# Haar-domain attention gated by a two-pass top-2 expert mixture

A Trainium2 kernel in raw Bass, and a series of changes to it. Each change is traced through the code, then its result is given.

The kernel normalizes 4096 tokens in four groups of eight 128-token tiles, picks two of eight experts per token, and scatters the rows with GpSimd into expert-ordered DRAM buffers. Two expert passes then take 39 tiles each through rings of eight row buffers: SP loads rows, TensorE transposes them and runs both layers, ScalarE copies and applies `Relu`, VectorE combines, and GpSimd scatters the result. Eight attention steps of four tiles run beside this: `BEFORE` of them before the first pass, those up to `BETWEEN` between the passes, and the rest in the tail. The tail applies `Silu` to the expert output `z`, and `gate_step` multiplies it by the attention result `s` and adds `x`. Each engine runs its own instruction stream, and counting semaphores alone order the streams against each other.

## The inputs

The reference program's inputs, by name, type and shape:

~~~text
L0_attn_query: float32 [16, 256, 128]
L0_attn_W_qkv: float32 [384, 128]
L0_attn_b_qkv: float32 [384]
L0_attn_W_out: float32 [128, 128]
L0_attn_b_out: float32 [128]
L0_attn_weight_q: float32 [16, 3, 8]
L0_attn_weight_v: float32 [16, 3, 8]
L0_ffn_gate_W: float32 [128, 8]
L0_ffn_gate_b: float32 [8]
L0_ffn_W1: float32 [8, 128, 256]
L0_ffn_b1: float32 [8, 256]
L0_ffn_W2: float32 [8, 256, 128]
L0_ffn_b2: float32 [8, 128]
L0_ffn_ln_gamma: float32 [128]
L0_ffn_ln_beta: float32 [128]
~~~

## The kernel

This version passes the check below. Parts that the changes do not touch are left out, as marked.

~~~python
from contextlib import ExitStack
import numpy as np
import concourse.bass as bass
from concourse import mybir
F32 = mybir.dt.float32
BF16 = mybir.dt.bfloat16
I32 = mybir.dt.int32
U32 = mybir.dt.uint32
ALU = mybir.AluOpType
ACT = mybir.ActivationFunctionType
AX_X = mybir.AxisListType.X
P = 128
E = 8
H = 256
TOKENS = 16 * 256
TILES = TOKENS // P
GT = 8
GROUPS = TILES // GT
ST = 4
STEPS = TILES // ST
K = 2
REG = TOKENS + P
ROWS = (E + 1) * REG
EXPERT_TILES = TILES - 1 + E
RING = 8
NORM_V = (5, 2, 2, 2)
BEFORE = 3
BETWEEN = 5
WARM = (14, 4, 0)
POOL_GATES = (1,5)
GATE_FROM = 6
LN_GROUPS = ((0, 1), (1, 2), (2, GROUPS))
PAIR = 2
TABLE = 48
W1_COLS = H + 2
ROW1 = P + 4
ROW2 = 2 * P + 2
NOWHERE = 1.0e6
EPS = 1e-5
C1 = 0.7071067811865476
# ... lines 41 to 54 left out
LEVELS = ((0, 16), (16, 32), (32, 64), (64, 128))
def consts():
    pad1 = np.zeros((P, ROW1), np.float32)
    pad1[:, P] = pad1[:, P + 3] = NOWHERE
    pad2 = np.zeros((P, ROW2), np.float32)
    pad2[:, 2 * P + 1] = NOWHERE
    p, t = np.arange(P), np.arange(TILES)
    line = np.concatenate([np.arange(E), np.tile(np.arange(E) * REG, K),
                           np.tril(np.ones((E, E))).ravel(), np.arange(EXPERT_TILES)]).astype(np.float32)
    square = {"identity": np.eye(P), "haar": haar_matrix(), "before": np.triu(np.ones((P, P)), 1),
              "tok": t[None, :] * P + p[:, None], "lines": np.tile(line, (P, 1))}
    return {"consts": np.concatenate([np.asarray(v, np.float32) for v in square.values()], axis=1),
            "haar_t": np.ascontiguousarray(haar_matrix().T), "pad1": pad1, "pad2": pad2}
def build(nc, io, out):
    ctx = ExitStack()
    with ctx:
        def sb(name, shape, dt=F32):
            return ctx.enter_context(nc.sbuf_tensor(name, shape, dt))
        def sem(name):
            return ctx.enter_context(nc.semaphore(name))
        rows1_dram = nc.dram_tensor("rows1", [ROWS, ROW1], F32).ap()
        rows2_dram = nc.dram_tensor("rows2", [ROWS, ROW2], F32).ap()
        z_dram = nc.dram_tensor("z_by_token", [TOKENS, P], F32).ap()
        b2_dram = nc.dram_tensor("b2_parts", [3, E, P], BF16).ap()
        wq, wv, wo = (sb(n, [P, P]) for n in ("wq", "wv", "wo"))
        vectors_bc = sb("vectors_bc", [P, 3 * P])
        bo_bc, gamma_bc, beta_bc = (vectors_bc[:, n * P:(n + 1) * P] for n in range(3))
        gw = sb("gw", [P, E])
        gb_bc = sb("gb_bc", [P, E])
        att_cols = sb("att_cols", [P, 8])
        att_scale = sb("att_scale", [P, 6])
        haar_t = sb("haar_t_sb", [P, P])
        before = sb("before_sb", [P, P], BF16)
        ones = sb("ones", [P, P], BF16)
        LINE = E + K * E + E * E + EXPERT_TILES
        consts_sb = sb("consts_sb", [P, 3 * P + TILES + LINE])
        ident, haar, before_f = (consts_sb[:, n * P:(n + 1) * P] for n in range(3))
# ... lines 92 to 157 left out
        bank = [ctx.enter_context(nc.psum_tensor(f"bank{i}", [P, 512], F32)) for i in range(8)]
# ... lines 159 to 232 left out
        passes = [Pass(0), Pass(1)]
        def tail_order():
            gated_steps = 0
            for n in range(BETWEEN, STEPS + 1):
                yield "attention", n
                while n >= GATE_FROM and gated_steps < min(2 * (n - GATE_FROM + 1), n):
                    yield "gate", gated_steps
                    gated_steps += 1
            for n in range(gated_steps, STEPS):
                yield "gate", n
# ... lines 243 to 248 left out
        z_v = z_dram.rearrange("(t p) d -> p t d", p=P)
        def cols(ap, t, n=1):
            return ap[:, t * P:(t + n) * P]
        def by_tile(ap, n):
            return ap.rearrange("p (t c) -> p t c", t=n)
        def entries(eng, table, k, first, n):
            top = (E - 1) if table is table_expert else E * REG
            width = E if table is pad_at else TABLE
            _, values = nc.values_load_multi_w_load_instructions(
                table[0:1, bass.ds(first + k * width, n)], engines=[eng.engine], min_val=0, max_val=top,
                skip_runtime_bounds_check_because="VectorE clamps every entry to this range")
            return values
        def fill(eng, k, dst, pad, done):
            for at in entries(eng, pad_at, k, 0, E):
                eng.dma_start(dst[bass.ds(at, P), :], pad[:, :]).then_inc(done, 16)
        def tiles(eng, first, end, step, table=None, k=0, ahead=0):
            def turn(t0, i, n):
                loaded = []
                def entry(j):
                    if not loaded:
                        loaded.extend(entries(eng, table, k, t0 + ahead, n))
                    return loaded[j]
                for j in range(n):
                    step(t0 + j, i + (first + j) // RING, (first + j) % RING, lambda j=j: entry(j))
            loops = (end - first) // RING
            with eng.Fori(0, loops) as i:
                turn(i * RING + first, i, RING)
            rest = first + loops * RING
            if rest < end:
                turn(rest, loops, end - rest)
        def gate_step(eng, n):
            eng.wait_ge(silu_done, n + 1)
            eng.wait_ge(s_sbuf, n + 1)
            eng.tensor_tensor(cols(z, n * ST, ST), cols(z, n * ST, ST), cols(s, n * ST, ST), ALU.mult)\
                .then_inc(gated[n], 1)
            eng.wait_ge(gated[n], 1)
            eng.tensor_tensor(cols(z, n * ST, ST), cols(z, n * ST, ST), cols(x, n * ST, ST), ALU.add)\
                .then_inc(gated[n], 1)
        block = ctx.enter_context(nc.Block())
        @block.sync
        def _(sp):
            for u in range(2):
                sp.dma_start(by_tile(cols(x, u * ST, ST), ST), query_v[:, u * ST:(u + 1) * ST, :]).then_inc(x_in[u], 16)
            for g in range(1, GROUPS):
                sp.dma_start(by_tile(cols(x, g * GT, GT), GT), query_v[:, g * GT:(g + 1) * GT, :])\
                    .then_inc(x_in[g + 1], 16)
# ... lines 295 to 297 left out
            for dst, src in loads:
                sp.dma_start(dst, src).then_inc(att_in, 16)
            sp.dma_start(b2_row[:, :], io["b2"]).then_inc(b_in, 16)
            late = [(w2[:, :].rearrange("p (e c d) -> p e c d", e=E, c=2),
                     io["w2"].rearrange("e (c p) d -> p e c d", p=P)),
# ... lines 303 to 313 left out
            sp.wait_ge(b_stored, 48)
            sp.wait_ge(zeroed, 1)
            sp.dma_start(b2[0:3, :], b2_dram.rearrange("k e n -> k (e n)")).then_inc(b_loaded, 16)
            sp.wait_ge(pads_known, 1)
            fill(sp, 0, rows1_dram, pad1, pads1)
            fill(sp, 1, rows2_dram, pad2, pads2)
            for ps in passes:
                src, width = (rows1_dram, ROW1) if ps.k == 0 else (rows2_dram, ROW2)
                def load_rows(t, turn, j, row):
                    sp.dma_start(row_in[j][:, 0:width], src[bass.ds(row, P), :]).then_inc(ps.rows_in[j], 16)
                sp.wait_ge(table_done, ps.k + 1)
# ... lines 325 to 329 left out
                else:
                    for j in range(RING):
                        sp.wait_ge(passes[0].sent[j], 16 * len(range(j, EXPERT_TILES, RING)))
                    sp.wait_ge(pads2, 16 * (E + 1))
                    sp.wait_ge(passes[0].row_read, EXPERT_TILES)
                for t, row in enumerate(first):
                    load_rows(t, 0, t, row)
                def step(t, turn, j, row):
                    row = row()
                    sp.wait_ge(ps.row_read, t - RING + 1)
                    load_rows(t, turn, j, row)
                tiles(sp, RING, EXPERT_TILES, step, table_row, ps.k)
            for j in range(RING):
                sp.wait_ge(passes[1].sent[j], 16 * len(range(j, EXPERT_TILES, RING)))
            for n in range(STEPS):
                sp.dma_start(by_tile(cols(z, n * ST, ST), ST), z_v[:, n * ST:(n + 1) * ST, :]).then_inc(z_in[n], 16)
            for n in range(STEPS):
                sp.wait_ge(gated[n], 2)
                sp.dma_start(out_v[:, n * ST:(n + 1) * ST, :], by_tile(cols(z, n * ST, ST), ST))\
                    .then_inc(out_stored, 16)
            sp.wait_ge(out_stored, 16 * STEPS)
        @block.gpsimd
        def _(pool):
            pool.memset(b2[:, :].bitcast(I32), 0).then_inc(zeroed, 1)
            pool.memset(ones[:, :], 1.0).then_inc(zeroed, 1)
            pool.memset(eps_col[:, :], EPS).then_inc(zeroed, 1)
            for g in range(GROUPS):
                pool.wait_ge(meta_done, g + 1)
                for t in range(GT):
                    pool.indirect_dma_start(
                        out=rows1_dram[:, :], out_offset=bass.IndirectOffsetOnAxis(ap=slot1[g][:, t:t + 1], axis=0),
                        in_=rows[g][:, t, :], in_offset=None,
                        bounds_check=ROWS - 1, oob_is_err=False).then_inc(sent[g], 16)
            for ps in passes:
                dst, width, last = (rows2_dram, ROW2, ROWS - 1) if ps.k == 0 else (z_dram, P, TOKENS - 1)
                def step(t, turn, j, _):
                    pool.wait_ge(ps.row_done, t + 1)
                    pool.sem_inc(ps.scattering, 1)
                    pool.indirect_dma_start(
                        out=dst[:, :], out_offset=bass.IndirectOffsetOnAxis(ap=place[j][:, 0:1], axis=0),
                        in_=row_out[j][:, 0:width], in_offset=None,
                        bounds_check=last, oob_is_err=False).then_inc(ps.sent[j], 16)
                tiles(pool, 0, EXPERT_TILES, step)
            for n in POOL_GATES:
                gate_step(pool, n)
        @block.tensor
        def _(pe):
            def transposes(g):
                for u in range(2):
                    if g > u:
                        pe.wait_ge(hx_sbuf, g - (g - 1 - u) % 2)
                    for t in range(ST):
                        at = ST * u + t
                        if at < NORM_V[g]:
                            pe.wait_ge(xn_done, sum(NORM_V[:g]) + at + 1)
                        else:
                            pe.wait_ge(xn_act, GT * g + at + 1 - sum(NORM_V[:g + 1]))
                        mm = pe.transpose(cols(ps_x[u], t), rows[g][:, ST * u + t, 0:P], ident[:, :])
                    mm.then_inc(xt_psum, 1)
            def gate(g):
                if g:
                    pe.wait_ge(logits_sbuf, g)
                for u in range(2):
                    pe.wait_ge(xt_sbuf, 2 * g + u + 1)
                    for t in range(ST):
                        at = (ST * u + t) * E
                        mm = pe.matmul(ps_lg[:, at:at + E], cols(xt[u], t), gw[:, :], start=True, stop=True)
                mm.then_inc(logits_psum, 1)
            def haar_coefs(n):
                if n < GROUPS:
                    pe.wait_ge(xt_sbuf, 2 * n + n % 2 + 1)
                if n >= 2:
                    pe.wait_ge(hx_sbuf, n - 1)
                for t in range(ST):
                    at = ST * n + t
                    mm = pe.matmul(cols(ps_x[n % 2], t), rows[at // GT][:, at % GT, 0:P], haar[:, :],
                                   start=True, stop=True)
                mm.then_inc(hx_psum, 1)
            def ranks(g):
                pe.wait_ge(onehot_done, g + 1)
                if g:
                    pe.wait_ge(carry_done, g)
                    pe.wait_ge(places_done, g)
                oh = onehot[:, :, :, :].rearrange("p t k e -> p t (k e)")
                n = K * E
                for t in range(GT):
                    pe.matmul(ps_rk[:, GT * n:GT * n + n], ones[:, :], oh[:, t, :], start=(t == 0), stop=(t == GT - 1))
                mm = pe.matmul(ps_rk[:, 0:GT * n], before[:, :], oh.rearrange("p t n -> p (t n)"),
                               start=True, stop=False, skip_group_check=True)
                for t in range(GT - 1):
                    later = GT - 1 - t
                    mm = pe.matmul(ps_rk[:, (t + 1) * n:GT * n].rearrange("p (t n) -> p t n", t=later), ones[:, :],
                                   oh[:, t:t + 1, :].to_broadcast([P, later, n]), start=False,
                                   stop=(t == GT - 2), skip_group_check=True)
                mm.then_inc(rank_psum, 1)
            def q_of(n):
                if n:
                    pe.wait_ge(qw_done, n)
                pe.wait_ge(hx_sbuf, n + 1)
                pe.matmul(ps_q[:, :], wq[:, :], hx[n][:, :], start=True, stop=True).then_inc(q_psum, 1)
            def v_of(n):
                if n:
                    pe.wait_ge(prod_done, n)
                pe.matmul(ps_v[:, :], wv[:, :], hx[n][:, :], start=True, stop=True).then_inc(v_psum, 1)
            def y_of(n):
                pe.wait_ge(prod_done, n + 1)
                if n:
                    pe.wait_ge(y_sbuf, n)
                for t in range(ST):
                    mm = pe.matmul(cols(ps_y, t), cols(prod[n % 2], t), wo[:, :], start=True, stop=True)
                mm.then_inc(y_psum, 1)
            def s_of(n):
                pe.wait_ge(y_sbuf, n + 1)
                if n:
                    pe.wait_ge(s_sbuf, n)
                pe.matmul(ps_s[:, :], haar_t[:, :], y_sb[n % 2][:, :], start=True, stop=True).then_inc(s_psum, 1)
            def attention(n):
                if n < STEPS:
                    q_of(n)
                if n:
                    y_of(n - 1)
                if n < STEPS:
                    v_of(n)
                if n:
                    s_of(n - 1)
                if n + GROUPS < STEPS:
                    haar_coefs(n + GROUPS)
            def keep_warm(n):
                for _ in range(n):
                    pe.matmul(ps_s[:, :], ones[:, :], ones[:, None, :].to_broadcast([P, 4, P]), start=True, stop=True)
            pe.wait_ge(zeroed, 3)
            keep_warm(WARM[0])
            pe.wait_ge(const_in, 16)
            pe.wait_ge(gate_in, 16)
            for g in range(GROUPS):
                transposes(g)
                if g in (1, 2):
                    keep_warm(WARM[g])
                gate(g)
                haar_coefs(g)
                if g == 0:
                    pe.wait_ge(set_up, 1)
                ranks(g)
            pe.wait_ge(att_in, 16 * 6)
            for n in range(BEFORE):
                attention(n)
            pe.wait_ge(b_loaded, 16)
            pe.wait_ge(late_in, 16 * 5)
            pe.wait_ge(prod_done, BEFORE)
            pe.wait_ge(hx_sbuf, min(BEFORE + GROUPS, STEPS))
            for ps in passes:
                def turn_rows(turn, j):
                    pe.wait_ge(ps.rows_in[j], 16 * (turn + 1))
                    pe.transpose(ps_t[j % 2][:, 0:P], row_in[j][:, 0:P], ident[:, :]).then_inc(ps.et_psum, 1)
                def layer1(t, j):
                    pe.wait_ge(ps.et_sbuf, t + 1)
                    for c in range(2):
                        mm = pe.matmul(cols(ps_h[j % 2], c), cols(w1[j % 4], c), et[j % 2][:, :], start=True, stop=True)
                    mm.then_inc(ps.hid_psum, 1)
                def layer2(t, j, expert, fresh=False):
                    pe.wait_ge(ps.hid_sbuf, t + 1)
                    if not fresh:
                        pe.wait_ge(ps.o_read, t - 1)
                    o = ps_o[j % 2][:, 0:P]
                    for c in range(2):
                        pe.matmul(o, cols(hid[j % 2], c), w2[:, bass.ds(expert * 2 * P + c * P, P)],
                                  start=(c == 0), stop=False)
                    pe.matmul(o, ones[:, :], b2[:, bass.ds(expert * P, P)],
                              start=False, stop=True).then_inc(ps.o_psum, 1)
                if ps.k == 1:
                    pe.wait_ge(passes[0].o_read, EXPERT_TILES)
                    for n in range(BEFORE, BETWEEN):
                        attention(n)
                    pe.wait_ge(prod_done, BETWEEN)
                    pe.wait_ge(hx_sbuf, min(BETWEEN + GROUPS, STEPS))
                pe.wait_ge(table_done, ps.k + 1)
                first = entries(pe, table_expert, ps.k, 0, 4)
                turn_rows(0, 0)
                turn_rows(0, 1)
                layer1(0, 0)
                turn_rows(0, 2)
                for t in range(1, 3):
                    layer1(t, t)
                    turn_rows(0, t + 2)
                    layer2(t - 1, t - 1, first[t - 1], fresh=True)
                def step(t, turn, j, expert, ahead=True):
                    layer1(t, j)
                    if ahead:
                        turn_rows(turn + (j + 2) // RING, (j + 2) % RING)
                    layer2(t - 1, (j - 1) % RING, expert())
                last = EXPERT_TILES - 2 - (EXPERT_TILES - 2 - 3) % RING
                tiles(pe, 3, last, step, table_expert, ps.k, ahead=-1)
                left = entries(pe, table_expert, ps.k, last - 1, EXPERT_TILES - last + 1)
                for n, t in enumerate(range(last, EXPERT_TILES)):
                    step(t, t // RING, t % RING, lambda n=n: left[n], ahead=t + 2 < EXPERT_TILES)
                t = EXPERT_TILES - 1
                layer2(t, t % RING, left[-1])
            pe.wait_ge(passes[1].o_read, EXPERT_TILES)
            for n in range(BETWEEN, STEPS + 1):
                attention(n)
        @block.scalar
        def _(act):
            act.dma_start(consts_sb[:, :], io["consts"]).then_inc(const_in, 16)
            act.dma_start(gw[:, :], io["gate_w"]).then_inc(gate_in, 16)
            act.dma_start(gb_bc[:, :], io["gate_b"].rearrange("(a n) -> a n", a=1).to_broadcast([P, E]))\
                .then_inc(gate_bias_in, 16)
            act.wait_ge(zeroed, 3)
            act.activation(warm[:, :], eps_col[:, 0:1], ACT.Sqrt)
            def deviations(n):
                act.wait_ge(moments_done, LN_GROUPS[n][1])
                t = slice(GT * LN_GROUPS[n][0], GT * LN_GROUPS[n][1])
                act.activation(dev[:, t], moments[:, t, 1], ACT.Sqrt, bias=eps_col[:, 0:1]).then_inc(dev_done, 1)
            def normalize(g):
                act.wait_ge(shift_done, [first < g + 1 for first, _ in LN_GROUPS].count(True))
                for t in range(NORM_V[g], GT):
                    at = GT * g + t
                    act.activation(rows[g][:, t, 0:P], cols(x, at), ACT.Identity,
                                   bias=shift[:, at:at + 1], scale=rstd[:, at:at + 1]).then_inc(xn_act, 1)
            def xt_copy(g):
                for u in range(2):
                    act.wait_ge(xt_psum, 2 * g + u + 1)
                    if g:
                        act.wait_ge(logits_psum, g)
                    act.activation(xt[u][:, :], ps_x[u][:, :], ACT.Copy).then_inc(xt_sbuf, 1)
            def hx_copy(n):
                act.wait_ge(hx_psum, n + 1)
                act.activation(hx[n][:, :], ps_x[n % 2][:, :], ACT.Copy).then_inc(hx_sbuf, 1)
            def exps(g):
                act.wait_ge(shifted_done, g + 1)
                if g:
                    act.wait_ge(weight1_done, 2 * g)
                act.activation(expd[:, :, :], shifted[:, :, :], ACT.Exp).then_inc(exp_done, 1)
            def qw_of(n):
                act.wait_ge(q_psum, n + 1)
                if n >= 2:
                    act.wait_ge(prod_done, n - 1)
                src, dst = by_tile(ps_q[:, :], ST), by_tile(qw[n % 2][:, :], ST)
                for k, (a, b) in enumerate(LEVELS):
# ... lines 568 to 570 left out
                    elif k < 3:
                        ins = act.activation(dst[:, :, a:b], src[:, :, a:b], ACT.Copy, scale=att_scale[:, 2 + k:3 + k])
                    else:
                        ins = act.activation(dst[:, :, a:b], src[:, :, a:b], ACT.Copy)
                ins.then_inc(qw_done, 1)
            def y_copy(n):
                act.wait_ge(y_psum, n + 1)
                if n >= 2:
                    act.wait_ge(s_psum, n - 1)
                act.activation(y_sb[n % 2][:, :], ps_y[:, :], ACT.Copy).then_inc(y_sbuf, 1)
            def attention(n):
                if n < STEPS:
                    qw_of(n)
                if n:
                    y_copy(n - 1)
                if n + GROUPS < STEPS:
                    hx_copy(n + GROUPS)
            deviations(0)
            normalize(0)
            xt_copy(0)
            deviations(1)
            act.activation(warm[:, :], eps_col[:, 0:1], ACT.Exp)
            hx_copy(0)
            normalize(1)
            exps(0)
            xt_copy(1)
            deviations(2)
            act.activation(warm[:, :], eps_col[:, 0:1], ACT.Exp)
            for g in range(2, GROUPS):
                normalize(g)
                hx_copy(g - 1)
                exps(g - 1)
                xt_copy(g)
            hx_copy(GROUPS - 1)
            exps(GROUPS - 1)
            act.wait_ge(set_up, 4)
            for n in range(BEFORE):
                attention(n)
            act.wait_ge(late_in, 16 * 5)
            act.wait_ge(table_done, 1)
            for ps in passes:
                def turned(t, j, expert):
                    act.activation(w1[j % 4][:, :], w1_all[:, bass.ds(expert * W1_COLS, W1_COLS)], ACT.Copy)
                    act.wait_ge(ps.et_psum, t + 1)
                    act.activation(et[j % 2][:, :], ps_t[j % 2][:, 0:P], ACT.Copy).then_inc(ps.et_sbuf, 1)
                def relu(t, j, fresh=False):
                    act.wait_ge(ps.hid_psum, t + 1)
                    if not fresh:
                        act.wait_ge(ps.o_psum, t - 1)
                    for c in range(2):
                        ins = act.activation(cols(hid[j % 2], c), cols(ps_h[j % 2], c), ACT.Relu,
                                             bias=w1[j % 4][:, H + c:H + c + 1])
                    ins.then_inc(ps.hid_sbuf, 1)
                def deviation(t, j, fresh=False):
                    act.wait_ge(ps.moments, t + 1)
                    if not fresh:
                        act.wait_ge(ps.rstd, t - 1)
                    act.activation(std2[j % 2][:, :], mv2[j % 2][:, 1:2], ACT.Sqrt, bias=eps_col[:, 0:1])\
                        .then_inc(ps.std, 1)
                if ps.k == 1:
                    for n in range(BEFORE, BETWEEN):
                        attention(n)
                    act.wait_ge(table_done, 2)
                    act.activation(std2[0][:, :], eps_col[:, 0:1], ACT.Sqrt)
                first = entries(act, table_expert, ps.k, 0, 6)
                turned(0, 0, first[0])
                turned(1, 1, first[1])
                for t in range(4):
                    relu(t, t, fresh=t < 2)
                    turned(t + 2, t + 2, first[t + 2])
                    if ps.k == 1 and t >= 2:
                        deviation(t - 2, t - 2, fresh=True)
                def step(t, turn, j, expert):
                    relu(t, j)
                    if expert is not None:
                        turned(t + 2, (j + 2) % RING, expert())
                    if ps.k == 1:
                        deviation(t - 2, (j - 2) % RING)
                tiles(act, 4, EXPERT_TILES - 2, step, table_expert, ps.k, ahead=2)
                for t in range(EXPERT_TILES - 2, EXPERT_TILES):
                    step(t, t // RING, t % RING, None)
                if ps.k == 1:
                    for t in range(EXPERT_TILES - 2, EXPERT_TILES):
                        deviation(t, t % RING)
            act.activation(warm[:, :], eps_col[:, 0:1], ACT.Silu)
            for what, n in tail_order():
                if what == "attention":
                    attention(n)
                else:
                    act.wait_ge(z_in[n], 16)
                    act.activation(cols(z, n * ST, ST), cols(z, n * ST, ST), ACT.Silu).then_inc(silu_done, 1)
        @block.vector
        def _(dve):
            def moments_of(g):
                dve.wait_ge(x_in[g + 1 if g else 0], 16)
                for t in range(GT * g, GT * g + GT):
                    if t == ST:
                        dve.wait_ge(x_in[1], 16)
                    ins = dve.bn_stats(stats[:, t, :], cols(x, t))
                ins.then_inc(stats_done, 1)
                dve.wait_ge(stats_done, g + 1)
                for t in range(GT * g, GT * g + GT):
                    ins = dve.bn_aggr(moments[:, t, :], stats[:, t, :])
                ins.then_inc(moments_done, 1)
            def rstd_of(n):
                t = slice(GT * LN_GROUPS[n][0], GT * LN_GROUPS[n][1])
                dve.wait_ge(dev_done, n + 1)
                dve.reciprocal(rstd[:, t], dev[:, t]).then_inc(rstd_done, 1)
                dve.wait_ge(rstd_done, n + 1)
                dve.scalar_tensor_tensor(shift[:, t], moments[:, t, 0], -1.0, rstd[:, t], ALU.mult, ALU.mult)\
                    .then_inc(shift_done, 1)
            def normalize(g):
                for t in range(NORM_V[g]):
                    at = GT * g + t
                    dve.tensor_scalar(rows[g][:, t, 0:P], cols(x, at), moments[:, at, 0:1],
                                      rstd[:, at:at + 1], ALU.subtract, ALU.mult).then_inc(xn_done, 1)
            def route(g):
                dve.wait_ge(logits_psum, g + 1)
                dve.tensor_tensor(logits[:, :, :], ps_lg[:, 0:GT * E].rearrange("p (t e) -> p t e", t=GT),
                                  gb_bc[:, None, :].to_broadcast([P, GT, E]), ALU.add).then_inc(logits_sbuf, 1)
                dve.wait_ge(logits_sbuf, g + 1)
                for t in range(GT):
                    ins = dve.max(top[:, t, :], logits[:, t, :])
                ins.then_inc(top_done, 1)
                dve.wait_ge(top_done, g + 1)
                for t in range(GT):
                    ins = dve.max_index(top_at[:, t, :], top[:, t, :], logits[:, t, :])
                ins.then_inc(top_at_done, 1)
                dve.tensor_tensor(shifted[:, :, 0:E], logits[:, :, :], top[:, :, 0:1].to_broadcast([P, GT, E]),
                                  ALU.subtract)
                dve.tensor_tensor(shifted[:, :, E], top[:, :, 1], top[:, :, 0], ALU.subtract)\
                    .then_inc(shifted_done, 1)
                dve.wait_ge(top_at_done, g + 1)
                if g:
                    dve.wait_ge(rank_psum, g)
                dve.tensor_tensor(onehot[:, :, :, :],
                                  iota_e[:, None, None, :].to_broadcast([P, GT, K, E]),
                                  top_at[:, :, 0:K][:, :, :, None].to_broadcast([P, GT, K, E]), ALU.is_equal)\
                    .then_inc(onehot_done, 1)
            def weights(g):
                dve.wait_ge(exp_done, g + 1)
                dve.tensor_reduce(total[:, :], expd[:, :, 0:E], AX_X, ALU.add).then_inc(total_done, 1)
                dve.wait_ge(total_done, g + 1)
                dve.reciprocal(rows[g][:, :, P + 1], total[:, :]).then_inc(weight1_done, 1)
                dve.wait_ge(weight1_done, 2 * g + 1)
                dve.tensor_tensor(rows[g][:, :, P + 2], expd[:, :, E], rows[g][:, :, P + 1], ALU.mult)\
                    .then_inc(weight1_done, 1)
            def place_rows(g):
                dve.wait_ge(rank_psum, g + 1)
                n = K * E
                dve.tensor_tensor(places[:, :, :], ps_rk[:, 0:GT * n].rearrange("p (t n) -> p t n", t=GT),
                                  carry[:, None, :].to_broadcast([P, GT, n]), ALU.add).then_inc(places_done, 1)
                dve.wait_ge(places_done, g + 1)
                dve.tensor_tensor(carry[:, :], carry[:, :], ps_rk[:, GT * n:GT * n + n], ALU.add)\
                    .then_inc(carry_done, 1)
                dve.tensor_tensor(chosen[:, :, :, :], places[:, :, :].rearrange("p t (k e) -> p t k e", k=K),
                                  onehot[:, :, :, :], ALU.mult).then_inc(chosen_done, 1)
                dve.wait_ge(chosen_done, g + 1)
                dve.tensor_reduce(slots[:, :, :], chosen[:, :, :, :], AX_X, ALU.add).then_inc(slots_done, 1)
                dve.tensor_copy(rows[g][:, :, P + 3], tok[:, g * GT:(g + 1) * GT])
                dve.wait_ge(slots_done, g + 1)
                dve.tensor_copy(rows[g][:, :, P], slots[:, :, 1])
                dve.tensor_copy(slot1[g][:, :], slots[:, :, 0]).then_inc(meta_done, 1)
            def attention(n):
                if n < STEPS:
                    dve.wait_ge(v_psum, n + 1)
                    dve.wait_ge(qw_done, n + 1)
                    if n >= 2:
                        dve.wait_ge(y_psum, n - 1)
                    v, q, o = (by_tile(a[:, :], ST) for a in (ps_v, qw[n % 2], prod[n % 2]))
                    b = LEVELS[0][1]
                    dve.scalar_tensor_tensor(o[:, :, 0:b], v[:, :, 0:b], att_scale[:, 1:2], q[:, :, 0:b],
                                             ALU.add, ALU.mult)
                    dve.tensor_tensor(o[:, :, b:P], v[:, :, b:P], q[:, :, b:P], ALU.mult).then_inc(prod_done, 1)
                if n:
                    dve.wait_ge(s_psum, n)
                    dve.tensor_tensor(by_tile(cols(s, (n - 1) * ST, ST), ST), by_tile(ps_s[:, :], ST),
                                      bo_bc[:, None, :].to_broadcast([P, ST, P]), ALU.add).then_inc(s_sbuf, 1)
            table_steps = [0]
            def table_next(ins):
                table_steps[0] += 1
                ins.then_inc(table_step, 1)
                dve.wait_ge(table_step, table_steps[0])
            def pad_places():
                dve.wait_ge(carry_done, GROUPS)
                dve.tensor_copy(pad_at[0:1, :], carry[0:1, :]).then_inc(pads_known, 1)
            def tile_counts():
                table_next(dve.tensor_tensor(counts[:, :], carry[0:1, :], region[0:1, :], ALU.subtract))
                table_next(dve.tensor_scalar(counts_i[:, :], counts[:, :], float(P - 1), None, ALU.add))
                table_next(dve.tensor_scalar(counts_i[:, :], counts_i[:, :], 7, None, ALU.logical_shift_right))
                table_next(dve.tensor_copy(n_tiles[:, :], counts_i[:, :]))
                for k in range(K):
                    nt = n_tiles[:, k * E:(k + 1) * E]
                    table_next(dve.tensor_tensor(tri[:, k, :, :], tril[0:1, :].rearrange("a (i j) -> a i j", i=E),
                                                 nt[:, None, :].to_broadcast([1, E, E]), ALU.mult))
                    table_next(dve.tensor_reduce(ends[:, k, :], tri[:, k, :, :], AX_X, ALU.add))
# ... lines 767 to 782 left out
            def set_up_attention():
                dve.wait_ge(att_in, 16 * 6)
                dve.tensor_tensor(att_scale[:, 2:5], att_cols[:, 2:5], att_cols[:, 5:8], ALU.mult).then_inc(set_up, 1)
                dve.tensor_scalar(att_scale[:, 1:2], att_cols[:, 1:2], 8 * C1 ** 3, None, ALU.mult)\
                    .then_inc(set_up, 1)
                dve.wait_ge(set_up, 3)
                dve.scalar_tensor_tensor(att_scale[:, 0:1], att_cols[:, 0:1], 8 * C1 ** 3, att_scale[:, 2:3],
                                         ALU.mult, ALU.mult).then_inc(set_up, 1)
            moments_of(0)
            rstd_of(0)
            normalize(0)
            dve.wait_ge(const_in, 16)
            dve.tensor_copy(before[:, :], before_f[:, :])
            dve.tensor_copy(carry[:, :], region).then_inc(set_up, 1)
            moments_of(1)
            rstd_of(1)
            normalize(1)
            dve.wait_ge(gate_bias_in, 16)
            route(0)
            moments_of(2)
            weights(0)
            place_rows(0)
            moments_of(3)
            rstd_of(2)
            for g in range(2, GROUPS):
                normalize(g)
            route(1)
            weights(1)
            place_rows(1)
            set_up_attention()
            dve.wait_ge(b_in, 16)
            dve.tensor_copy(b2_part[:, 0, :], b2_row[:, :]).then_inc(b_parts, 1)
            dve.wait_ge(b_parts, 1)
            dve.tensor_tensor(b2_rest[:, 0, :], b2_row[:, :], b2_part[:, 0, :], ALU.subtract).then_inc(b_parts, 1)
            dve.wait_ge(b_parts, 2)
            dve.tensor_copy(b2_part[:, 1, :], b2_rest[:, 0, :]).then_inc(b_parts, 1)
# ... lines 819 to 834 left out
            ps = passes[0]
            def step1(t, turn, j, _=None, fresh=False):
                a, b = row_in[j], row_out[j]
                if not fresh:
                    dve.wait_ge(ps.sent[j], 16 * turn)
                dve.wait_ge(ps.o_psum, t + 1)
                dve.tensor_copy(place[j][:, :], a[:, P:P + 1])
                eo = ps_o[j % 2][:, 0:P]
                dve.scalar_tensor_tensor(b[:, 0:P], eo, 0.5, a[:, 0:P], ALU.mult, ALU.add)
                dve.scalar_tensor_tensor(b[:, P:2 * P], eo, a[:, P + 1:P + 2], a[:, 0:P], ALU.mult, ALU.add)\
                    .then_inc(ps.o_read, 1)
                dve.tensor_copy(b[:, 2 * P:2 * P + 2], a[:, P + 2:P + 4]).then_inc(ps.row_read, 1)
# ... lines 847 to 852 left out
            def mix(t, j):
                c = j % 2
                dve.wait_ge(ps2.o_psum, t + 1)
                dve.scalar_tensor_tensor(res[c][:, :], ps_o[c][:, 0:P], row_in[j][:, 2 * P:2 * P + 1],
                                         row_in[j][:, P:2 * P], ALU.mult, ALU.add).then_inc(ps2.o_read, 1)
            def statistics(t, j):
                dve.wait_ge(ps2.o_read, t + 1)
                dve.bn_stats(st2[j % 2][:, :], res[j % 2][:, :]).then_inc(ps2.stats, 1)
            def spread(t, j):
                dve.bn_aggr(mv2[j % 2][:, :], st2[j % 2][:, :]).then_inc(ps2.moments, 1)
            def centre(t, j):
                dve.wait_ge(ps2.moments, t + 1)
                dve.scalar_tensor_tensor(cent[j % 4][:, :], res[j % 2][:, :], mv2[j % 2][:, 0:1], gamma_bc[:, :],
                                         ALU.subtract, ALU.mult).then_inc(ps2.cent, 1)
            def invert(t, j):
                dve.wait_ge(ps2.std, t + 1)
                dve.reciprocal(rstd2[j % 2][:, :], std2[j % 2][:, :]).then_inc(ps2.rstd, 1)
            def finish(t, j):
                dve.wait_ge(ps2.cent, t + 1)
                dve.wait_ge(ps2.rstd, t + 1)
                dve.scalar_tensor_tensor(row_out[j][:, 0:P], cent[j % 4][:, :], rstd2[j % 2][:, 0:1],
                                         beta_bc[:, :], ALU.mult, ALU.add).then_inc(ps2.row_done, 1)
            def token(t, turn, j, fresh):
                if fresh:
                    dve.wait_ge(passes[0].sent[j], 16 * len(range(j, EXPERT_TILES, RING)))
                else:
                    dve.wait_ge(ps2.sent[j], 16 * turn)
                dve.tensor_copy(place[j][:, :], row_in[j][:, 2 * P + 1:2 * P + 2]).then_inc(ps2.row_read, 1)
            def step2(t, turn, j, _=None, fresh=False, behind=2):
                j1, j2 = (j - 1) % RING, (j - 2) % RING
                mix(t, j)
# ... lines 884 to 906 left out
def kernel(L0_attn_query, L0_attn_W_qkv, L0_attn_b_qkv, L0_attn_W_out, L0_attn_b_out, L0_attn_weight_q,
# ... lines 908 to 927 left out
    io = {n: nc.dram_tensor(f"in_{n}", v.shape, mybir.dt.from_np(v.dtype), kind="ExternalInput").ap()
          for n, v in arrays.items()}
    out = nc.dram_tensor("out", (16, 256, P), F32, kind="ExternalOutput").ap()
# ... lines 931 to 934 left out
~~~

## The check

Each version is built for the chip and then run in the instruction-level simulator with its race detector on. The run must end, and the outputs must be finite and agree with the reference within bounds. A version can fail by a data race (a PSUM bank conflict among them), a semaphore race, a deadlock, NaN or inf, wrong values, a read of memory that it has not written, or a refusal by the build. The simulator fills memory that was never written with NaN and refuses most reads of bytes that still belong to an earlier tile.

## Change 1, to the kernel above

~~~diff
--- before.py
+++ after.py
@@ -25,9 +25,9 @@
 RING = 8
 NORM_V = (5, 2, 2, 2)
 BEFORE = 3
-BETWEEN = 5
+BETWEEN = 4
 WARM = (14, 4, 0)
-POOL_GATES = (1,5)
+POOL_GATES = (0,2,5)
 GATE_FROM = 6
 LN_GROUPS = ((0, 1), (1, 2), (2, GROUPS))
 PAIR = 2
@@ -628,10 +628,10 @@
                     act.activation(std2[j % 2][:, :], mv2[j % 2][:, 1:2], ACT.Sqrt, bias=eps_col[:, 0:1])\
                         .then_inc(ps.std, 1)
                 if ps.k == 1:
+                    act.activation(warm[:, :], eps_col[:, 0:1], ACT.Sqrt)
                     for n in range(BEFORE, BETWEEN):
                         attention(n)
                     act.wait_ge(table_done, 2)
-                    act.activation(std2[0][:, :], eps_col[:, 0:1], ACT.Sqrt)
                 first = entries(act, table_expert, ps.k, 0, 6)
                 turned(0, 0, first[0])
                 turned(1, 1, first[1])
@@ -652,7 +652,6 @@
                 if ps.k == 1:
                     for t in range(EXPERT_TILES - 2, EXPERT_TILES):
                         deviation(t, t % RING)
-            act.activation(warm[:, :], eps_col[:, 0:1], ACT.Silu)
             for what, n in tail_order():
                 if what == "attention":
                     attention(n)
~~~

The change lowers `BETWEEN` to 4, gives GpSimd gate steps 0, 2 and 5, moves the `Sqrt` preload ahead of the between-pass attention with `warm` as its target, and drops the `Silu` preload. Two things are to be checked: whether the `prod_done` and `hx_sbuf` waits at the new `BETWEEN` protect every PSUM bank pass two reuses, and whether each `gated[n]` is raised by exactly one engine.

With `BETWEEN` at 4, `for n in range(BEFORE, BETWEEN):` on TensorE runs only `attention(3)`: `q_of(3)`, `y_of(2)`, `v_of(3)`, `s_of(2)`, `haar_coefs(7)`. VectorE raises `prod_done` to 4 after reading `ps_v` and after waiting for `qw_done` at 4, so that wait covers `ps_v` and `ps_q`. `s_of(2)` has itself waited for `y_sbuf` at 3, which covers `ps_y`. The `hx_sbuf` wait is min(8, 8) = 8, and `hx_copy(7)` is the eighth and last coefficient copy out of `ps_x`. The next attention write of `ps_s`, by `s_of(3)` in the tail, waits for `s_sbuf` at 3, and the kernel above, which passes, has no `s_sbuf` wait between its last `s_of` and pass two either.

`gate_step` raises `gated[n]` twice. GpSimd's loop visits 0, 2 and 5 once each, which leaves 1, 3, 4, 6 and 7 to VectorE, whose tail is among the lines left out. Each semaphore ends at the 2 that SP waits for.

The moved `Sqrt` writes `warm`, and `deviation` still fills `std2[0]` itself. The Trainium skill, "ScalarE: Activation LUTs", says the compiler puts a table load before each activation needing one, so dropping the `Silu` preload costs only time.

Verdict: it passes the check.

Result: the version passed the check.

## Change 2, to the kernel above

~~~diff
--- before.py
+++ after.py
@@ -24,10 +24,10 @@
 EXPERT_TILES = TILES - 1 + E
 RING = 8
 NORM_V = (5, 2, 2, 2)
-BEFORE = 3
+BEFORE = 4
 BETWEEN = 5
 WARM = (14, 4, 0)
-POOL_GATES = (1,5)
+POOL_GATES = (1,4,6)
 GATE_FROM = 6
 LN_GROUPS = ((0, 1), (1, 2), (2, GROUPS))
 PAIR = 2
~~~

The change runs four attention steps instead of three before the first expert pass, leaving one between the passes, and gives GpSimd gate steps 1, 4 and 6. Two things are to be checked: whether the `hx_sbuf` and `prod_done` waits before the first pass match the counts that four steps produce, and whether every `gate_step` on GpSimd follows its `silu_done` and `s_sbuf` counts.

TensorE's `for n in range(BEFORE):` now runs `attention(0)` to `attention(3)`. VectorE's `attention` raises `prod_done` once per step, so `pe.wait_ge(prod_done, BEFORE)` asks for the 4 that four products give. Setup's four `hx_copy` calls bring `hx_sbuf` to 4, and steps 0 to 3 add coefficients 4 to 7, so min(4 + 4, 8) = 8 is met. Between the passes, `attention(4)` adds one product and no coefficients, because `n + GROUPS < STEPS` is false. The waits there are 5 and min(9, 8) = 8, and both are reached.

`for n in POOL_GATES:` stands after all scatters on GpSimd. Each `gate_step` opens with waits at n + 1, which is 2, 5 and 7 for steps 1, 4 and 6. ScalarE raises `silu_done` in ascending step order and VectorE raises `s_sbuf` likewise. The Trainium skill, "TensorE: Matmul & The Clock Gate", calls both queues strict FIFO, so a count of n + 1 means step n is finished. `tail_order` yields all eight gate steps, so every count arrives. The add then waits for `gated[n]` at 1.

Verdict: it passes the check.

Result: the version passed the check.

## Change 3, to the kernel above

~~~diff
--- before.py
+++ after.py
@@ -25,10 +25,10 @@
 RING = 8
 NORM_V = (5, 2, 2, 2)
 BEFORE = 3
-BETWEEN = 5
+BETWEEN = 4
 WARM = (14, 4, 0)
 POOL_GATES = (1,5)
-GATE_FROM = 6
+GATE_FROM = 5
 LN_GROUPS = ((0, 1), (1, 2), (2, GROUPS))
 PAIR = 2
 TABLE = 48
~~~

The change moves one attention step from between the expert passes to the tail and lets gating start after attention step 5 instead of 6. Two things are to be checked: whether `tail_order` yields each gate step only after the attention call that produces its `s_sbuf` count, and whether `prod_done` and `hx_sbuf` at the new `BETWEEN` cover the PSUM reads outstanding before pass two.

`tail_order` starts at `BETWEEN` = 4 and allows `min(2 * (n - GATE_FROM + 1), n)` gates after attention n. That gives attention 4; attention 5 with gates 0 and 1; attention 6 with gates 2 and 3; attention 7 with gates 4 and 5; attention 8 with gates 6 and 7. VectorE's `attention(n)` adds `ps_s` for step n - 1, so gate k needs attention k + 1. The four pairs need calls 2, 4, 6 and 8 and follow calls 5, 6, 7 and 8. ScalarE's `z_in[n]` wait depends on pass-two scatters, and ScalarE's pass-two work precedes its tail, so gating earlier blocks nothing that `z_in` needs.

Between the passes only `attention(3)` remains. `prod_done` at 4 follows VectorE's read of `ps_v` and its wait for `qw_done` at 4, so `ps_q` has been read too. `haar_coefs(7)` is the last coefficient step, and `hx_sbuf` at min(8, 8) = 8 covers `ps_x`. `s_of(2)` waited for `y_sbuf` at 3, which covers `ps_y`, and the next attention write of `ps_s`, in `s_of(3)`, waits for `s_sbuf` at 3.

Verdict: it passes the check.

Result: the version passed the check.

## Change 4, to the kernel above

~~~diff
--- before.py
+++ after.py
@@ -469,14 +469,16 @@
                 haar_coefs(g)
                 if g == 0:
                     pe.wait_ge(set_up, 1)
-                ranks(g)
+                    pe.wait_ge(zeroed, 3)
+                    ranks(0)
+            ranks(GROUPS - 1)
             pe.wait_ge(att_in, 16 * 6)
             for n in range(BEFORE):
                 attention(n)
             pe.wait_ge(b_loaded, 16)
             pe.wait_ge(late_in, 16 * 5)
             pe.wait_ge(prod_done, BEFORE)
-            pe.wait_ge(hx_sbuf, min(BEFORE + GROUPS, STEPS))
+            pe.wait_ge(hx_sbuf, BEFORE + GROUPS)
             for ps in passes:
                 def turn_rows(turn, j):
                     pe.wait_ge(ps.rows_in[j], 16 * (turn + 1))
@@ -588,20 +590,17 @@
             deviations(0)
             normalize(0)
             xt_copy(0)
+            hx_copy(0)
             deviations(1)
-            act.activation(warm[:, :], eps_col[:, 0:1], ACT.Exp)
-            hx_copy(0)
+            exps(0)
             normalize(1)
-            exps(0)
-            xt_copy(1)
-            deviations(2)
-            act.activation(warm[:, :], eps_col[:, 0:1], ACT.Exp)
-            for g in range(2, GROUPS):
-                normalize(g)
-                hx_copy(g - 1)
-                exps(g - 1)
+            for g in range(1, GROUPS):
                 xt_copy(g)
-            hx_copy(GROUPS - 1)
+                if g > 1:
+                    exps(g - 1)
+                if g + 1 < GROUPS:
+                    normalize(g + 1)
+                hx_copy(g)
             exps(GROUPS - 1)
             act.wait_ge(set_up, 4)
             for n in range(BEFORE):
@@ -652,13 +651,12 @@
                 if ps.k == 1:
                     for t in range(EXPERT_TILES - 2, EXPERT_TILES):
                         deviation(t, t % RING)
+            for n in range(BETWEEN, STEPS + 1):
+                attention(n)
             act.activation(warm[:, :], eps_col[:, 0:1], ACT.Silu)
-            for what, n in tail_order():
-                if what == "attention":
-                    attention(n)
-                else:
-                    act.wait_ge(z_in[n], 16)
-                    act.activation(cols(z, n * ST, ST), cols(z, n * ST, ST), ACT.Silu).then_inc(silu_done, 1)
+            for n in range(STEPS):
+                act.wait_ge(z_in[n], 16)
+                act.activation(cols(z, n * ST, ST), cols(z, n * ST, ST), ACT.Silu).then_inc(silu_done, 1)
         @block.vector
         def _(dve):
             def moments_of(g):
~~~

The change calls `ranks` only for the first and last groups, reorders ScalarE's setup without `deviations(2)` or the `Exp` preloads, and puts all tail attention before the `Silu` steps. Two things are to be checked: whether `rank_psum` reaches each count `place_rows` waits for before `ranks(GROUPS - 1)` needs its results, and whether `dev_done` reaches the count `rstd_of(2)` waits for.

`ranks` now runs for group 0 inside the loop and for group 3 after it, so `rank_psum` can reach 2 in all. `place_rows(0)` gets its 1. `place_rows(1)` waits for 2, which only `ranks(GROUPS - 1)` would raise, and that call waits for `carry_done` at 3, which needs `place_rows(1)` and `place_rows(2)`. This is a closed circle, but VectorE stops before it.

ScalarE's new order calls `deviations(0)` and `deviations(1)`, so `dev_done` ends at 2. On VectorE, `rstd_of(2)` stands after `place_rows(0)` and `moments_of(3)` and before `route(1)` and `place_rows(1)`, and it waits for `dev_done` at 3. That count never comes.

VectorE therefore parks in `rstd_of(2)` with `shift_done` at 2. ScalarE reaches `normalize(2)`, which waits for `shift_done` at 3. TensorE enters `transposes(2)`, which waits for `xn_done` at 5 + 2 + 1 = 8, while VectorE's `normalize(0)` and `normalize(1)` gave 7 and its `normalize(2)` lies behind `rstd_of(2)`. All three engines stand still.

Verdict: it deadlocks.

Result: the version deadlocked.

~~~text
DeadlockException: Deadlock detected!
simulate(): machine quiescent with 32 timeline(s) still parked — deadlock:
  core 0 I-1085: parked on DeviceAcquire { device: Engine { engine: PE, component: WAIT_STAGE }, role: OTHER, parts: DeviceParts { mask: 65535, mode: 0 } }
  core 0 I-1085: parked on SemWait { wait: SyncWait { sync_type: semaphore, id: 119, ant_name: Some("xn_done"), wait_mode: sem_ge_imm, wait_value: Some(8), wait_reg: None }, receive_overhead_ns: 29 }
  core 0 I-1087: parked on DeviceAcquire { device: Engine { engine: PE, component: WAIT_STAGE }, role: OTHER, parts: DeviceParts { mask: 65535, mode: 0 } }
  core 0 I-1089: parked on DeviceAcquire { device: Engine { engine: PE, component: WAIT_STAGE }, role: OTHER, parts: DeviceParts { mask: 65535, mode: 0 } }
[cut]
~~~
